# A change to a kernel

A Trainium2 kernel in raw Bass. Each change is traced through the code before it is run; then its result is given, and at the end why.

## The inputs

From the reference program:

~~~python
kernel_name = 'mk_lm_tower_d1_tok_ids1024_r4_de65ca'
~~~

The reference program's inputs, by name, type and shape:

~~~text
x: int32 [128, 128]
L0_tok_weight: float32 [32000, 256]
L0_attn_W_qkv: float32 [256, 768]
L0_attn_qn_w: float32 [256]
L0_attn_kn_w: float32 [256]
L0_attn_W_out: float32 [256, 256]
L0_attn_b_out: float32 [256]
L0_ffn_w_gate: int32 [768, 256]
L0_ffn_w_up: int32 [768, 256]
L0_ffn_w_down: int32 [256, 768]
~~~

## The kernel

This version passes the check below. Parts that the changes do not touch are left out, as marked.

~~~python
from contextlib import ExitStack
import concourse.bass as bass
from concourse import mybir
ALU = mybir.AluOpType
ACT = mybir.ActivationFunctionType
F32 = mybir.dt.float32
F16 = mybir.dt.float16
BF16 = mybir.dt.bfloat16
I32 = mybir.dt.int32
U32 = mybir.dt.uint32
AX_X = mybir.AxisListType.X
P = 128
TILES = 2
BLOCK = 32
HEAD = 16
W_SCALE = 32.0
# ... lines 17 to 20 left out
INT8 = 127.0
EPS_LN = 1e-5
EPS_RMS = 1e-6
EPS_DEN = 1e-6
class Group:
    def __init__(self, pair, offset):
        self.pair, self.offset = pair, offset
    def plus(self, n):
        return Group(self.pair, self.offset + n)
    @property
    def slot(self):
        return self.offset % 2
    @property
    def first(self):
        return isinstance(self.pair, int) and self.offset == 0
    def past(self, n):
        return not isinstance(self.pair, int) or self.offset >= n
    def count(self, per, done=0):
        return self.pair * (2 * per) + (self.offset * per + done)
    def slot_count(self, per, done=0):
        return self.pair * per + (self.offset // 2 * per + done)
def lm_tower(nc, tokens, table, w_qkv, qn_w, kn_w, norm_cols, w_out, b_out, w_gate, w_up, w_down, out):
    N, B = tokens.shape
    VOCAB, D = table.shape
    HID = w_gate.shape[1]
    NG = B // TILES
    C = D // P
    J = HID // P
    NB = TILES * D // BLOCK
    HC = P // HEAD
    TOK = TILES * P
    HB = 3
    KVW = P + HC
    assert J % HB == 0 and N == P and D == 256 and TILES == 2 and B % TILES == 0 and HID % P == 0
    ctx = ExitStack()
    with ctx:
        def sb(name, shape, dt):
            return ctx.enter_context(nc.sbuf_tensor(name, shape, dt))
# ... lines 59 to 67 left out
        wout_h = sb("wout_h", [P, C, D], F16)
        wout_l = sb("wout_l", [P, C, D], F16)
# ... lines 70 to 80 left out
        bias_row = sb("bias_row", [P, D], F32)
# ... lines 82 to 85 left out
        minus_half = sb("minus_half", [P, TILES], F32)
        plus_half = sb("plus_half", [P, TILES], F32)
        eps_ln = sb("eps_ln", [P, TILES], F32)
# ... lines 89 to 99 left out
        h0 = sb("h0", [P, 2, TILES * D], F32)
        stats1 = sb("stats1", [P, TILES, 6], F32)
        mv1 = sb("mv1", [P, TILES, 2], F32)
        var1 = sb("var1", [P, TILES], F32)
        rstd1 = sb("rstd1", [P, TILES], F32)
        xn = sb("xn", [P, TILES * D], F32)
        x_parts = sb("x_parts", [P, 2, C, TILES, P], F16)
        x_t = sb("x_t", [P, 2 * C * TILES, P], F16)
# ... lines 108 to 113 left out
        q_sq = sb("q_sq", [P, C, TOK], F32)
        q_sum = sb("q_sum", [P, TOK], F32)
        q_var = sb("q_var", [P, TILES], F32)
        q_eps = sb("q_eps", [P, TILES], F32)
        kv = sb("kv", [P, TILES, C, KVW], F32)
        den = sb("den", [P, TILES, C, HC], F32)
        rec = sb("rec", [P, TILES, C, HC], F32)
# ... lines 121 to 126 stand in the diff
        var2 = sb("var2", [P, TILES], F32)
        rstd2 = sb("rstd2", [P, TILES], F32)
        yn = sb("yn", [P, TILES * D], F32)
        y_parts = sb("y_parts", [P, 2, C, TILES, P], F16)
        y_t = sb("y_t", [P, 2 * C * TILES, P], F16)
        sg = sb("sg", [P, 2, TOK], F32)
        hid = sb("hid", [P, HB, TOK], F32)
        hid_h = sb("hid_h", [P, J, TOK], F16)
        hid_l = sb("hid_l", [P, J, TOK], F16)
        result = sb("result", [P, 2, TILES * D], F32)
        ps_k = [ps(f"ps_k{t}", [P, 2 * D]) for t in range(TILES)]
        ps_q = ps("ps_q", [P, 2 * D])
        ps_p = ps("ps_p", [P, 2 * D])
        ps_s = ps("ps_s", [P, 2 * D])
        ps_g = [ps(f"ps_g{b}", [P, 2, TOK]) for b in range(2)]
        ps_d = ps("ps_d", [P, TILES, D])
# ... lines 143 to 156 left out
        wout_low = sem("wout_low")
# ... lines 158 to 160 left out
        seen = sem("seen")
# ... lines 162 to 171 left out
        h0_done = sem("h0_done")
# ... lines 173 to 175 left out
        rstd1_done = sem("rstd1_done")
        bias_done = sem("bias_done")
        xn_done = sem("xn_done")
        xt_landed = sem("xt_landed")
        xh_done = sem("xh_done")
        xl_done = sem("xl_done")
        kvp_done = sem("kvp_done")
        q_done = sem("q_done")
# ... lines 184 to 189 left out
        qsq_done = sem("qsq_done")
        qsum_done = sem("qsum_done")
        qss_done = sem("qss_done")
        qvar_done = sem("qvar_done")
        qeps_done = sem("qeps_done")
# ... lines 195 to 197 left out
        den_done = sem("den_done")
        rec_done = sem("rec_done")
        on_done = sem("on_done")
        ot_landed = sem("ot_landed")
        oh_done = sem("oh_done")
        ol_done = sem("ol_done")
        proj_done = sem("proj_done")
        h1_done = sem("h1_done")
        stats2_done = sem("stats2_done")
        mv2_done = sem("mv2_done")
        var2_done = sem("var2_done")
        rstd2_done = sem("rstd2_done")
        yn_done = sem("yn_done")
        yt_landed = sem("yt_landed")
        yh_done = sem("yh_done")
        yl_done = sem("yl_done")
        gu_done = sem("gu_done")
        sg_done = sem("sg_done")
        hid_done = sem("hid_done")
        hh_done = sem("hh_done")
        hl_done = sem("hl_done")
        down_done = sem("down_done")
        res_done = sem("res_done")
        stored = [sem(f"stored_{s}") for s in range(2)]
        out_v = out.rearrange("(g t p) d -> g p t d", t=TILES, p=P)
        def parts(ap):
            v = ap.rearrange("p (n c t) e -> p n c (t e)", n=2, c=C)
            return v[:, 0], v[:, 1]
        def by_chunk(ap):
            return ap.rearrange("p (t c e) -> p c t e", t=TILES, c=C)
        def chunks(ap):
            return ap.rearrange("p (c e) -> p c e", c=C)
# ... lines 230 to 245 stand in the diff
            sp.dma_start(idx_all[:, :], tokens).then_inc(idx_landed, 16)
            sp.dma_start(norm_row[:, 0, :], qn_w.partition_broadcast(P)).then_inc(small_landed, 16)
            sp.dma_start(norm_row[:, 1, :], kn_w.partition_broadcast(P)).then_inc(small_landed, 16)
            sp.dma_start(norm_col[:, :, :], norm_cols).then_inc(small_landed, 16)
            sp.dma_start(bias_row[:, :], b_out.partition_broadcast(P)).then_inc(small_landed, 16)
            sp.dma_start(wqkv_f[:, :, :], w_qkv.rearrange("(c p) n -> p c n", p=P)).then_inc(wqkv_landed, 16)
            for t in range(TILES):
                sp.wait_ge(rows_landed[0][t], 16)
            sp.dma_start(wout_f[:, :, :], w_out.rearrange("(c p) n -> p c n", p=P)).then_inc(wout_landed, 16)
            sp.dma_start(gate_i[:, :, :], w_gate.rearrange("(c p) n -> p c n", p=P)).then_inc(ffn_landed, 16)
            sp.dma_start(up_i[:, :, :], w_up.rearrange("(c p) n -> p c n", p=P)).then_inc(ffn_landed, 16)
            sp.dma_start(down_i[:, :, :], w_down.rearrange("(j p) n -> p j n", p=P)).then_inc(ffn_landed, 16)
            def transpose(dst, src, landed):
# ... lines 259 to 284 stand in the diff
        @block.gpsimd
        def _(pool):
            pool.memset(heads[:, :, :], 1.0).then_inc(set_pool, 1)
            pool.memset(ones_col[:, :], 1.0).then_inc(set_pool, 1)
            pool.memset(minus_half[:, :], -0.5).then_inc(set_pool, 1)
            pool.memset(plus_half[:, :], 0.5).then_inc(set_pool, 1)
            pool.memset(eps_ln[:, :], EPS_LN).then_inc(set_pool, 1)
            pool.memset(eps_k[:, :], EPS_RMS * W_SCALE ** 2).then_inc(set_pool, 1)
# ... lines 293 to 295 left out
            pool.wait_ge(set_pool, 7)
# ... lines 297 to 304 stand in the diff
                                       ALU.subtract).then_inc(hl_done, 1)
                def gather(t):
                    pool.indirect_dma_start(
# ... lines 308 to 317 stand in the diff
                    cols = m.count(TILES)
                    if isinstance(cols, int):
                        src = idx_all[:, cols:cols + TILES]
                    else:
                        src = idx_all[:, bass.ds(cols, TILES)]
                    for t in range(TILES):
# ... lines 324 to 336 stand in the diff
                    pool.wait_ge(var1_done, q.count(1, 1))
# ... lines 338 to 345 stand in the diff
                        pool.wait_ge(xs_done, m.count(1, -1))
                if attn:
                    pool.wait_ge(ssq_done, a.count(TILES, TILES))
                    pool.tensor_tensor(k_var[:, :], k_ssq[:, :], eps_k[:, :], ALU.add).then_inc(kvar_done, 1)
                    pool.wait_ge(kvar_done, a.count(1, 1))
                    if a.past(1):
                        pool.wait_ge(kvps_done, a.count(TILES))
# ... lines 353 to 365 stand in the diff
                        pool.wait_ge(pow2_done, n.count(1))
                        pool.wait_ge(shifted_done, n.count(1))
# ... lines 368 to 390 stand in the diff
            for c in range(C):
                act.wait_ge(wqkv_scaled, 2 * c + 2)
# ... lines 393 to 400 stand in the diff
                                   accum_out=k_ssq[:, t:t + 1]).then_inc(ssq_done, 1)
                def k_relu_tile(t):
                    if a.past(1):
                        act.wait_ge(kvps_done, a.count(TILES, t + 1 - TILES))
                    act.activation(k_relu[:, t, :], ps_k[t][:, 0:D], ACT.Relu).then_inc(kr_done, 1)
                def v_tile(t):
                    act.wait_ge(beta_done, a.count(1, 1))
# ... lines 408 to 416 stand in the diff
                    act.wait_ge(hid_done, fg.count(J, j + 1))
                    if fg.past(1):
                        act.wait_ge(down_done, fg.count(J, j + 1 - J))
# ... lines 420 to 438 stand in the diff
                        act.wait_ge(qsum_done, a.count(1))
                    act.activation(q_sq[:, :, :], ps_q[:, :].rearrange("p (c n) -> p c n", c=C),
                                   ACT.Square).then_inc(qsq_done, 1)
                    v_tile(0)
                    v_tile(1)
                    if a.past(1):
# ... lines 445 to 447 left out
                    if a.first:
                        act.wait_ge(ffn_landed, 48)
# ... lines 450 to 463 stand in the diff
                        act.wait_ge(proj_done, a.count(1))
                    for t in range(TILES):
# ... lines 466 to 481 stand in the diff
            done = [0]
# ... lines 483 to 487 left out
            chain(dve.tensor_scalar(sign_row[:, :, :], norm_row[:, :, :], 0.0, 2.0 * W_SCALE, ALU.is_ge, ALU.mult))
            chain(dve.tensor_scalar(sign_row[:, :, :], sign_row[:, :, :], -W_SCALE, None, ALU.add))
            chain(dve.tensor_tensor(norm_abs[:, :], norm_col[:, 0, :], norm_col[:, 1, :], ALU.mult))
            chain(dve.tensor_scalar(norm_neg[:, :], norm_abs[:, :], -1.0, None, ALU.mult))
# ... lines 492 to 498 left out
            def low_weights():
                for c in range(C):
                    dve.wait_ge(wqkv_high, c + 1)
                    dve.tensor_tensor(wqkv_l[:, c, :], wqkv_f[:, c, :], wqkv_h[:, c, :],
                                      ALU.subtract).then_inc(wqkv_low, 1)
                dve.wait_ge(wout_high, 1)
                dve.scalar_tensor_tensor(wout_l[:, :, :], wout_f[:, :, :], W_SCALE, wout_h[:, :, :],
                                         ALU.mult, ALU.subtract).then_inc(wout_low, 1)
            def masks():
                dve.wait_ge(set_pool, SET_POOL)
                for c in range(C):
                    dve.tensor_scalar(kv_mask[:, c, :], heads[:, :, :].rearrange("p h e -> p (h e)"),
# ... lines 511 to 518 stand in the diff
                        dve.wait_ge(hl_done, fg.count(J, j + 1 - HB))
                    dve.scalar_tensor_tensor(hid[:, j % HB, :], ps_g[j % 2][:, 1, :], 0.5 / INT8, sg[:, j % 2, :],
                                             ALU.mult, ALU.mult).then_inc(hid_done, 1)
                def kv_out(t):
                    if a.first and t == 0:
                        dve.wait_ge(masks_ready, 2 * C)
                    dve.wait_ge(kvps_done, a.count(TILES, t + 1))
                    if a.past(1):
                        dve.wait_ge(o_done, a.count(TILES, t + 1 - TILES))
                    src = ps_kv[t][:, 0:C * (P + 1)].rearrange("p (c e) -> p c e", c=C)
                    dve.tensor_tensor(kv[:, t, :, 0:P], src[:, :, 0:P], kv_mask[:, :, :], ALU.mult).then_inc(kv_done, 1)
                    dve.tensor_tensor(kv[:, t, :, P:KVW], src[:, :, P:P + 1].to_broadcast([P, C, HC]),
                                      sum_mask[:, :, :], ALU.mult).then_inc(kv_done, 1)
                def normaliser(t):
                    dve.wait_ge(o_done, a.count(TILES, t + 1))
                    src = ps_o[t][:, 0:C * KVW].rearrange("p (c e) -> p c e", c=C)
                    dve.tensor_scalar(den[:, t, :, :], src[:, :, P:KVW], q_eps[:, t:t + 1], None,
                                      ALU.add).then_inc(den_done, 1)
                def inverse(t):
                    dve.wait_ge(den_done, a.count(TILES, t + 1))
                    dve.reciprocal(rec[:, t, :, :], den[:, t, :, :]).then_inc(rec_done, 1)
                def normalise(t):
                    if a.past(1):
                        dve.wait_ge(ol_done, a.count(TILES, t + 1 - TILES))
                    dve.wait_ge(rec_done, a.count(TILES, t + 1))
                    src = ps_o[t][:, 0:C * KVW].rearrange("p (c e) -> p c e", c=C)
                    dve.tensor_tensor(on[:, t, :].rearrange("p (c h e) -> p c h e", c=C, h=HC),
                                      src[:, :, 0:P].rearrange("p c (h e) -> p c h e", h=HC),
                                      rec[:, t, :, :].unsqueeze(3).to_broadcast([P, C, HC, HEAD]),
                                      ALU.mult).then_inc(on_done, 1)
                def attention_low(t):
# ... lines 550 to 571 stand in the diff
                        dve.bn_stats(stats1[:, t, :], h0[:, q.slot, t * D:(t + 1) * D]).then_inc(stats1_done, 1)
                    dve.wait_ge(stats1_done, q.count(TILES, TILES))
                    dve.sem_inc(seen, 1)
                    for t in range(TILES):
# ... lines 576 to 620 stand in the diff
                        dve.wait_ge(xs_done, n.count(1))
                    dve.reciprocal(inv_scale[:, :], scale[:, :]).then_inc(inv_done, 1)
# ... lines 623 to 650 stand in the diff
                                      ALU.bitwise_and).then_inc(pow2_done, 1)
                    dve.wait_ge(pow2_done, n.count(1, 1))
                    if n.past(1):
                        dve.wait_ge(grid_done, n.count(1))
                    dve.tensor_scalar(magic[:, :], pow2[:, :], MIN_POW, TO_ULP, ALU.max, ALU.mult).then_inc(magic_done, 1)
# ... lines 656 to 678 stand in the diff
            pe.wait_ge(set_pool, SET_POOL)
            def high_products(dst, x, w_h, w_l):
                for c in range(C):
                    pe.matmul(dst, *order(x, w_h, c), start=(c == 0), stop=False)
                    pe.matmul(dst, *order(x, w_l, c), start=False, stop=False)
            def low_products(dst, x, w_h):
                for c in range(C):
                    last = pe.matmul(dst, *order(x, w_h, c), start=False, stop=(c == C - 1))
# ... lines 687 to 694 stand in the diff
                            pe.wait_ge(kv_done, a.count(2 * TILES))
                    else:
                        if a.past(1):
                            pe.wait_ge(on_done, a.count(TILES))
                    xt = [lambda c, s=s: s[:, c, t * P:(t + 1) * P] for s in parts(x_t[:, :, :])]
                    w = [lambda c, s=s: s[:, c, D:3 * D] for s in (wqkv_h, wqkv_l)]
                    if t == 0:
                        if a.first:
                            pe.wait_ge(wqkv_low, C)
                        pe.wait_ge(xt_landed, a.count(16, 16))
                    high_products(ps_k[t][:, :], xt[0], w[0], w[1])
                    low_products(ps_k[t][:, :], xt[1], w[0]).then_inc(kvp_done, 1)
                def down(fg, j):
                    pe.wait_ge(hl_done, fg.count(J, j + 1))
                    if j == 0:
                        if fg.past(1):
                            pe.wait_ge(res_done, fg.count(1))
                    for t in range(TILES):
                        for n, part in enumerate((hid_h, hid_l)):
                            last = pe.matmul(ps_d[:, t, :], part[:, j, t * P:(t + 1) * P], down_w[:, j, :],
                                             start=(j == 0 and t == 0 and n == 0),
# ... lines 716 to 727 stand in the diff
                                last = pe.matmul(ps_g[j % 2][:, m, :], w[:, c, j * P:(j + 1) * P], part[:, c, :],
                                                 start=(n == 0 and m == 0 and c == 0),
                                                 stop=(n == 1 and m == 1 and c == C - 1), skip_group_check=True)
                    last.then_inc(gu_done, 1)
                def kv_product(t):
                    pe.wait_ge(v_done, a.count(TILES, t + 1))
                    for c in range(C):
                        last = pe.matmul(ps_kv[t][:, c * (P + 1):(c + 1) * (P + 1)],
                                         k_relu[:, t, c * P:(c + 1) * P], v_aug[:, t, c, :], start=True, stop=True)
                    last.then_inc(kvps_done, 1)
                def attend(t):
# ... lines 739 to 741 left out
                    for c in range(C):
                        last = pe.matmul(ps_o[t][:, c * KVW:(c + 1) * KVW], q_relu[:, c, t * P:(t + 1) * P],
                                         kv[:, t, c, :], start=True, stop=True)
                    last.then_inc(o_done, 1)
# ... lines 746 to 751 stand in the diff
                        w = [lambda c, s=s: s[:, c, m * P:(m + 1) * P] for s in (wqkv_h, wqkv_l)]
                        xt = [lambda c, s=s: s[:, c, :] for s in parts(x_t[:, :, :])]
                        high_products(ps_q[:, m * TOK:(m + 1) * TOK], xt[0], w[0], w[1])
# ... lines 755 to 762 stand in the diff
                    kv_product(0)
                    kv_product(1)
                if attn:
                    if a.past(1):
                        pe.wait_ge(h1_done, a.count(1))
                    pe.wait_ge(qsum_done, a.count(1, 1))
                    for t in range(TILES):
                        last = pe.matmul(ps_p[:, t:t + 1], q_sum[:, t * P:(t + 1) * P], ones_col[:, :],
                                         start=True, stop=True)
                    last.then_inc(qss_done, 1)
                    attend(0)
# ... lines 774 to 806 stand in the diff
# ... lines 807 to 835 left out
~~~

## The check

Each version is built for the chip and then run in the instruction-level simulator with its race detector on. The run must end, and the outputs must be finite and agree with the reference within bounds. A version can fail by a data race, a semaphore race, a deadlock, NaN or inf, wrong values, a read of memory that it has not written, or a refusal by the build. The simulator fills memory that was never written with NaN and refuses most reads of bytes that still belong to an earlier tile.

## Change 1, to the kernel above

~~~diff
--- before.py
+++ after.py
@@ -121,6 +121,7 @@
         on = sb("on", [P, TILES, D], F32)
         o_parts = sb("o_parts", [P, 2, C, TILES, P], F16)
         o_t = sb("o_t", [P, 2 * C * TILES, P], F16)
+        h0_bias = sb("h0_bias", [P, TILES * D], F32)
         h1 = sb("h1", [P, 2, TILES * D], F32)
         stats2 = sb("stats2", [P, TILES, 6], F32)
         mv2 = sb("mv2", [P, TILES, 2], F32)
@@ -230,16 +231,16 @@
         blocks = lambda ap: ap.rearrange("p (b e) -> p b e", e=BLOCK)
         def spread(ap):
             return ap.unsqueeze(2).to_broadcast([P, NB, BLOCK])
-        FIRST_LOOP, LAST_LOOP = 3, NG - 5
+        FIRST_LOOP, LAST_LOOP = 4, NG - 5
         PAIRS = (LAST_LOOP - FIRST_LOOP + 1) // 2
         def run(eng, step):
             for g in range(-4, FIRST_LOOP):
-                step(Group(0, g), True, g + 3 >= 0, g + 2 >= 0, g + 1 >= 0, g >= 0, g >= 1)
+                step(Group(0, g), True, g >= -3, g >= -2, g >= -1, g >= 0, g >= 1, g >= 2)
             with eng.Fori(0, PAIRS) as pair:
                 for o in range(2):
-                    step(Group(pair, FIRST_LOOP + o), True, True, True, True, True, True)
-            for g in range(FIRST_LOOP + 2 * PAIRS, NG + 1):
-                step(Group(0, g), g + 4 < NG, g + 3 < NG, g + 2 < NG, g + 1 < NG, g < NG, True)
+                    step(Group(pair, FIRST_LOOP + o), True, True, True, True, True, True, True)
+            for g in range(FIRST_LOOP + 2 * PAIRS, NG + 2):
+                step(Group(0, g), g + 4 < NG, g + 3 < NG, g + 2 < NG, g + 1 < NG, g < NG, g - 1 < NG, True)
         block = ctx.enter_context(nc.Block())
         @block.sync
         def _(sp):
@@ -259,26 +260,26 @@
                 sp.sem_inc(transposing, 1)
                 sp.dma_start_transpose(dst[:, :, :], src[:, :, :, :, :].rearrange("p n c t e -> p (n c t e)")
                                        ).then_inc(landed, 16)
-            def step(g, load, quant, norm, attn, ffn, tail):
-                q, a, f, b = g.plus(2), g.plus(1), g, g.plus(-1)
-                if ffn:
-                    sp.wait_ge(yl_done, f.count(TILES, TILES))
-                    transpose(y_t, y_parts, yt_landed)
+            def step(g, load, quant, norm, attn, proj, ffn, tail):
+                q, a, f, c = g.plus(2), g.plus(1), g, g.plus(-2)
                 if norm:
                     sp.wait_ge(xl_done, q.count(1, 1))
                     transpose(x_t, x_parts, xt_landed)
-                if attn:
-                    sp.wait_ge(ol_done, a.count(TILES, TILES))
-                    transpose(o_t, o_parts, ot_landed)
                 if tail:
-                    sp.wait_ge(res_done, b.count(1, 1))
-                    row = b.count(1)
-                    src = result[:, b.slot, :].rearrange("p (t d) -> p t d", t=TILES)
+                    sp.wait_ge(res_done, c.count(1, 1))
+                    row = c.count(1)
+                    src = result[:, c.slot, :].rearrange("p (t d) -> p t d", t=TILES)
                     if isinstance(row, int):
                         dst = out_v[row]
                     else:
                         dst = out_v[bass.ds(row, 1)].rearrange("g p t d -> (g p) t d")
-                    sp.dma_start(dst, src).then_inc(stored[b.slot], 16)
+                    sp.dma_start(dst, src).then_inc(stored[c.slot], 16)
+                if attn:
+                    sp.wait_ge(ol_done, a.count(TILES, TILES))
+                    transpose(o_t, o_parts, ot_landed)
+                if proj:
+                    sp.wait_ge(yl_done, f.count(TILES, TILES))
+                    transpose(y_t, y_parts, yt_landed)
             run(sp, step)
             for s in range(2):
                 sp.wait_ge(stored[s], 16 * (NG // 2))
@@ -297,8 +298,8 @@
             pool.affine_select(out=heads[:, :, :], in_=heads[:, :, :], compare_op=ALU.is_ge, fill=0.0,
                                base=HEAD - 1, pattern=[[HEAD, HC], [0, HEAD]], channel_multiplier=-1).then_inc(set_pool, 1)
             pool.wait_ge(idx_landed, 16)
-            def step(g, load, quant, norm, attn, ffn, tail):
-                m, n, q, a, f, b = g.plus(4), g.plus(3), g.plus(2), g.plus(1), g, g.plus(-1)
+            def step(g, load, quant, norm, attn, proj, ffn, tail):
+                m, n, q, a, f, b, c = (g.plus(i) for i in (4, 3, 2, 1, 0, -1, -2))
                 def low_part(fg, j):
                     pool.wait_ge(hh_done, fg.count(J, j + 1))
                     pool.tensor_tensor(hid_l[:, j, :], hid[:, j % HB, :], hid_h[:, j, :],
@@ -308,10 +309,12 @@
                         raw[:, m.slot, t * D:(t + 1) * D], None, table,
                         bass.IndirectOffsetOnAxis(ap=idx_now[:, m.slot, t:t + 1].bitcast(U32), axis=0),
                     ).then_inc(rows_landed[m.slot][t], 16)
+                if tail:
+                    low_part(c, 4)
                 if norm:
                     pool.wait_ge(grid_done, q.count(1, 1))
                     if q.past(2):
-                        pool.wait_ge(h1_done, q.count(1, -1))
+                        pool.wait_ge(bias_done, q.count(1, -1))
                     pool.tensor_tensor(blocks(h0[:, q.slot, :]), blocks(grid[:, :]), spread(scale[:, :]),
                                        ALU.mult).then_inc(h0_done, 1)
                 if load:
@@ -324,13 +327,8 @@
                         if m.past(2):
                             pool.wait_ge(rows_landed[m.slot][t], m.slot_count(16))
                     pool.tensor_copy(idx_now[:, m.slot, :], src).then_inc(idx_staged, 1)
-                if ffn:
-                    pool.wait_ge(mv2_done, f.count(TILES, TILES))
-                    pool.tensor_tensor(var2[:, :], mv2[:, :, 1], eps_ln[:, :], ALU.add).then_inc(var2_done, 1)
-                    pool.wait_ge(var2_done, f.count(1, 1))
-                    if f.past(1):
-                        pool.wait_ge(yn_done, f.count(TILES))
-                    pool.tensor_tensor(rstd2[:, :], var2[:, :], minus_half[:, :], ALU.pow).then_inc(rstd2_done, 1)
+                if tail:
+                    low_part(c, 5)
                 if norm:
                     pool.wait_ge(mv1_done, q.count(TILES, TILES))
                     pool.tensor_tensor(var1[:, :], mv1[:, :, 1], eps_ln[:, :], ALU.add).then_inc(var1_done, 1)
@@ -338,8 +336,6 @@
                     if q.past(1):
                         pool.wait_ge(xn_done, q.count(TILES))
                     pool.tensor_tensor(rstd1[:, :], var1[:, :], minus_half[:, :], ALU.pow).then_inc(rstd1_done, 1)
-                if tail:
-                    low_part(b, 5)
                 if load:
                     pool.wait_ge(idx_staged, m.count(1, 1))
                     if m.past(2):
@@ -353,13 +349,6 @@
                     pool.tensor_tensor(v_aug[:, :, :, P], k_var[:, :].unsqueeze(2).to_broadcast([P, TILES, C]),
                                        minus_half[:, 0:1].unsqueeze(2).to_broadcast([P, TILES, C]),
                                        ALU.pow).then_inc(beta_done, 1)
-                if load:
-                    gather(0)
-                if attn:
-                    pool.wait_ge(qvar_done, a.count(1, 1))
-                    if a.past(1):
-                        pool.wait_ge(den_done, a.count(TILES))
-                    pool.tensor_tensor(q_eps[:, :], q_var[:, :], plus_half[:, :], ALU.pow).then_inc(qeps_done, 1)
                 if quant:
                     pool.wait_ge(inv_done, n.count(1, 1))
                     if n.past(1):
@@ -368,23 +357,35 @@
                     pool.tensor_tensor(blocks(xs[:, :]), blocks(raw[:, n.slot, :]), spread(inv_scale[:, :]),
                                        ALU.mult).then_inc(xs_done, 1)
                 if load:
-                    gather(1)
-                if ffn:
-                    low_part(f, 0)
-                    low_part(f, 1)
+                    gather(0)
                 if quant:
                     pool.wait_ge(magic_done, n.count(1, 1))
                     pool.tensor_tensor(shifted[:, :], xs[:, :], magic[:, :], ALU.add).then_inc(shifted_done, 1)
+                if attn:
+                    pool.wait_ge(qvar_done, a.count(1, 1))
+                    if a.past(1):
+                        pool.wait_ge(den_done, a.count(TILES))
+                    pool.tensor_tensor(q_eps[:, :], q_var[:, :], plus_half[:, :], ALU.pow).then_inc(qeps_done, 1)
+                if load:
+                    gather(1)
+                if proj:
+                    pool.wait_ge(mv2_done, f.count(TILES, TILES))
+                    pool.tensor_tensor(var2[:, :], mv2[:, :, 1], eps_ln[:, :], ALU.add).then_inc(var2_done, 1)
+                    pool.wait_ge(var2_done, f.count(1, 1))
+                    if f.past(1):
+                        pool.wait_ge(yn_done, f.count(TILES))
+                    pool.tensor_tensor(rstd2[:, :], var2[:, :], minus_half[:, :], ALU.pow).then_inc(rstd2_done, 1)
                 if ffn:
-                    low_part(f, 2)
-                    low_part(f, 3)
+                    low_part(b, 0)
                 if quant:
                     pool.wait_ge(shifted_done, n.count(1, 1))
                     if n.past(1):
                         pool.wait_ge(h0_done, n.count(1))
                     pool.tensor_tensor(grid[:, :], shifted[:, :], magic[:, :], ALU.subtract).then_inc(grid_done, 1)
                 if ffn:
-                    low_part(f, 4)
+                    low_part(b, 1)
+                    low_part(b, 2)
+                    low_part(b, 3)
             run(pool, step)
         @block.scalar
         def _(act):
@@ -393,8 +394,8 @@
                 act.activation(wqkv_h[:, c, :], wqkv_f[:, c, :], ACT.Copy).then_inc(wqkv_high, 1)
             act.wait_ge(wout_landed, 16)
             act.activation(wout_h[:, :, :], wout_f[:, :, :], ACT.Copy, scale=W_SCALE).then_inc(wout_high, 1)
-            def step(g, load, quant, norm, attn, ffn, tail):
-                q, a, f, b = g.plus(2), g.plus(1), g, g.plus(-1)
+            def step(g, load, quant, norm, attn, proj, ffn, tail):
+                q, a, f, b, c = (g.plus(i) for i in (2, 1, 0, -1, -2))
                 def k_square(t):
                     act.wait_ge(kvp_done, a.count(TILES, t + 1))
                     act.activation(sq_junk[:, t, :], ps_k[t][:, 0:D], ACT.Square, scale=D ** -0.5,
@@ -408,9 +409,9 @@
                     act.activation(v_aug[:, t, :, 0:P], ps_k[t][:, D:2 * D].rearrange("p (c e) -> p c e", c=C),
                                    ACT.Copy, scale=v_aug[:, t, 0, P:P + 1]).then_inc(v_done, 1)
                 def hidden(j):
-                    act.wait_ge(gu_done, f.count(J, j + 1))
-                    if f.past(1) or j >= 2:
-                        act.wait_ge(hid_done, f.count(J, j + 1 - 2))
+                    act.wait_ge(gu_done, b.count(J, j + 1))
+                    if b.past(1) or j >= 2:
+                        act.wait_ge(hid_done, b.count(J, j + 1 - 2))
                     act.activation(sg[:, j % 2, :], ps_g[j % 2][:, 0, :], ACT.Silu,
                                    scale=1.0 / INT8).then_inc(sg_done, 1)
                 def high_part(fg, j):
@@ -420,19 +421,18 @@
                     act.activation(hid_h[:, j, :], hid[:, j % HB, :], ACT.Copy).then_inc(hh_done, 1)
                 if attn:
                     k_square(0)
+                    k_relu_tile(0)
                 if tail:
-                    high_part(b, 5)
-                if attn:
-                    k_relu_tile(0)
+                    high_part(c, 5)
+                if attn:
                     k_square(1)
                     k_relu_tile(1)
-                if ffn:
-                    if f.past(1):
-                        act.wait_ge(yt_landed, f.count(16))
-                        act.wait_ge(gu_done, f.count(J))
-                    for t in range(TILES):
-                        act.wait_ge(yn_done, f.count(TILES, t + 1))
-                        act.activation(y_parts[:, 0, :, t, :], chunks(yn[:, t * D:(t + 1) * D]), ACT.Copy).then_inc(yh_done, 1)
+                if norm:
+                    act.wait_ge(xn_done, q.count(TILES, TILES))
+                    if q.past(1):
+                        act.wait_ge(xt_landed, q.count(16))
+                        act.wait_ge(q_done, q.count(1))
+                    act.activation(x_parts[:, 0], by_chunk(xn[:, :]), ACT.Copy).then_inc(xh_done, 1)
                 if attn:
                     act.wait_ge(q_done, a.count(1, 1))
                     if a.past(1):
@@ -450,14 +450,6 @@
                         act.activation(gate_w[:, :, :], gate_i[:, :, :], ACT.Copy).then_inc(ffn_w_ready, 1)
                         act.activation(up_w[:, :, :], up_i[:, :, :], ACT.Copy).then_inc(ffn_w_ready, 1)
                         act.activation(down_w[:, :, :], down_i[:, :, :], ACT.Copy).then_inc(ffn_w_ready, 1)
-                if norm:
-                    act.wait_ge(xn_done, q.count(TILES, TILES))
-                    if q.past(1):
-                        act.wait_ge(xt_landed, q.count(16))
-                        act.wait_ge(q_done, q.count(1))
-                    act.activation(x_parts[:, 0], by_chunk(xn[:, :]), ACT.Copy).then_inc(xh_done, 1)
-                if ffn:
-                    hidden(0)
                 if attn:
                     if a.past(1):
                         act.wait_ge(ot_landed, a.count(16))
@@ -466,16 +458,25 @@
                         act.wait_ge(on_done, a.count(TILES, t + 1))
                         act.activation(o_parts[:, 0, :, t, :], chunks(on[:, t, :]), ACT.Copy).then_inc(oh_done, 1)
                 if ffn:
-                    high_part(f, 0)
+                    hidden(0)
                     hidden(1)
-                    high_part(f, 1)
+                    high_part(b, 0)
+                if proj:
+                    if f.past(1):
+                        act.wait_ge(yt_landed, f.count(16))
+                        act.wait_ge(gu_done, f.count(J))
+                    for t in range(TILES):
+                        act.wait_ge(yn_done, f.count(TILES, t + 1))
+                        act.activation(y_parts[:, 0, :, t, :], chunks(yn[:, t * D:(t + 1) * D]), ACT.Copy).then_inc(yh_done, 1)
+                if ffn:
+                    high_part(b, 1)
                     hidden(2)
+                    high_part(b, 2)
                     hidden(3)
-                    high_part(f, 2)
+                    high_part(b, 3)
                     hidden(4)
-                    high_part(f, 3)
+                    high_part(b, 4)
                     hidden(5)
-                    high_part(f, 4)
             run(act, step)
         @block.vector
         def _(dve):
@@ -511,8 +512,8 @@
                                       norm_abs[:, c:c + 1], None, ALU.mult).then_inc(masks_ready, 1)
                     dve.tensor_scalar(sum_mask[:, c, :], heads[:, :, 0], norm_abs[:, c:c + 1], None,
                                       ALU.mult).then_inc(masks_ready, 1)
-            def step(g, load, quant, norm, attn, ffn, tail):
-                n, q, a, f, b = g.plus(3), g.plus(2), g.plus(1), g, g.plus(-1)
+            def step(g, load, quant, norm, attn, proj, ffn, tail):
+                n, q, a, f, b, c = (g.plus(i) for i in (3, 2, 1, 0, -1, -2))
                 def hidden(fg, j):
                     dve.wait_ge(sg_done, fg.count(J, j + 1))
                     if fg.past(1) or j >= HB:
@@ -550,22 +551,8 @@
                     dve.wait_ge(oh_done, a.count(TILES, t + 1))
                     dve.tensor_tensor(o_parts[:, 1, :, t, :], chunks(on[:, t, :]), o_parts[:, 0, :, t, :],
                                       ALU.subtract).then_inc(ol_done, 1)
-                if ffn:
-                    dve.wait_ge(proj_done, f.count(1, 1))
-                    dve.wait_ge(bias_done, f.count(1, 1))
-                    dve.scalar_tensor_tensor(h1[:, f.slot, :], ps_p[:, :], W_SCALE ** -2, h0[:, f.slot, :],
-                                             ALU.mult, ALU.add).then_inc(h1_done, 1)
-                    dve.wait_ge(h1_done, f.count(1, 1))
-                    for t in range(TILES):
-                        dve.bn_stats(stats2[:, t, :], h1[:, f.slot, t * D:(t + 1) * D]).then_inc(stats2_done, 1)
-                    if f.past(1):
-                        dve.wait_ge(var2_done, f.count(1))
-                    dve.wait_ge(stats2_done, f.count(TILES, TILES))
-                    dve.sem_inc(seen, 1)
-                    for t in range(TILES):
-                        dve.bn_aggr(mv2[:, t, :], stats2[:, t, :]).then_inc(mv2_done, 1)
                 if tail:
-                    hidden(b, 5)
+                    hidden(c, 5)
                 if norm:
                     dve.wait_ge(h0_done, q.count(1, 1))
                     for t in range(TILES):
@@ -576,45 +563,26 @@
                         dve.bn_aggr(mv1[:, t, :], stats1[:, t, :]).then_inc(mv1_done, 1)
                     if q.first:
                         masks()
-                if ffn:
-                    dve.wait_ge(rstd2_done, f.count(1, 1))
-                    if f.past(1):
-                        dve.wait_ge(yl_done, f.count(TILES))
-                    for t in range(TILES):
-                        dve.tensor_scalar(yn[:, t * D:(t + 1) * D], h1[:, f.slot, t * D:(t + 1) * D],
-                                          mv2[:, t, 0:1], rstd2[:, t:t + 1], ALU.subtract,
-                                          ALU.mult).then_inc(yn_done, 1)
-                    for t in range(TILES):
-                        dve.wait_ge(yh_done, f.count(TILES, t + 1))
-                        dve.tensor_tensor(y_parts[:, 1, :, t, :], chunks(yn[:, t * D:(t + 1) * D]),
-                                          y_parts[:, 0, :, t, :], ALU.subtract).then_inc(yl_done, 1)
-                if norm:
-                    dve.wait_ge(rstd1_done, q.count(1, 1))
-                    if q.past(1):
-                        dve.wait_ge(xh_done, q.count(1))
-                        dve.wait_ge(xl_done, q.count(1))
-                    for t in range(TILES):
-                        dve.tensor_scalar(xn[:, t * D:(t + 1) * D], h0[:, q.slot, t * D:(t + 1) * D],
-                                          mv1[:, t, 0:1], rstd1[:, t:t + 1], ALU.subtract,
-                                          ALU.mult).then_inc(xn_done, 1)
                 if quant:
                     for t in range(TILES):
                         dve.wait_ge(rows_landed[n.slot][t], n.slot_count(16, 16))
                     dve.tensor_reduce(amax[:, :], blocks(raw[:, n.slot, :]), AX_X, ALU.max,
                                       apply_absolute_value=True).then_inc(amax_done, 1)
-                if attn:
-                    dve.wait_ge(qsq_done, a.count(1, 1))
-                    if a.past(1):
-                        dve.wait_ge(qss_done, a.count(1))
-                    dve.tensor_tensor(q_sum[:, :], q_sq[:, 0, :], q_sq[:, 1, :], ALU.add).then_inc(qsum_done, 1)
                 if quant:
                     dve.wait_ge(amax_done, n.count(1, 1))
                     if n.past(1):
                         dve.wait_ge(h0_done, n.count(1))
                     dve.tensor_scalar(scale[:, :], amax[:, :], 1.0 / MAX_VAL, 2.0 ** -126, ALU.mult,
                                       ALU.max).then_inc(scale_done, 1)
-                if attn:
-                    kv_out(0)
+                if norm:
+                    dve.wait_ge(rstd1_done, q.count(1, 1))
+                    if q.past(1):
+                        dve.wait_ge(xh_done, q.count(1))
+                        dve.wait_ge(xl_done, q.count(1))
+                    for t in range(TILES):
+                        dve.tensor_scalar(xn[:, t * D:(t + 1) * D], h0[:, q.slot, t * D:(t + 1) * D],
+                                          mv1[:, t, 0:1], rstd1[:, t:t + 1], ALU.subtract,
+                                          ALU.mult).then_inc(xn_done, 1)
                 if quant:
                     dve.wait_ge(scale_done, n.count(1, 1))
                     if n.past(1):
@@ -623,28 +591,19 @@
                     if n.first:
                         scale_wqkv(0)
                 if attn:
-                    kv_out(1)
-                if attn:
-                    dve.wait_ge(qss_done, a.count(1, 1))
-                    dve.tensor_scalar(q_var[:, :], ps_p[:, 0:TILES], EPS_DEN ** 2 / D,
-                                      EPS_DEN ** 2 * EPS_RMS * W_SCALE ** 2, ALU.mult, ALU.add).then_inc(qvar_done, 1)
-                    dve.wait_ge(qeps_done, a.count(1, 1))
-                    normaliser(0)
-                    inverse(0)
-                    normaliser(1)
-                    normalise(0)
-                    inverse(1)
-                    normalise(1)
-                    attention_low(0)
-                if ffn:
-                    hidden(f, 0)
-                if attn:
-                    attention_low(1)
+                    dve.wait_ge(qsq_done, a.count(1, 1))
+                    if a.past(1):
+                        dve.wait_ge(qss_done, a.count(1))
+                    dve.tensor_tensor(q_sum[:, :], q_sq[:, 0, :], q_sq[:, 1, :], ALU.add).then_inc(qsum_done, 1)
                 if norm:
                     dve.wait_ge(xh_done, q.count(1, 1))
                     dve.tensor_tensor(x_parts[:, 1], by_chunk(xn[:, :]), x_parts[:, 0], ALU.subtract).then_inc(xl_done, 1)
-                if ffn:
-                    hidden(f, 1)
+                if tail:
+                    dve.wait_ge(down_done, c.count(J, J))
+                    if c.past(2):
+                        dve.wait_ge(stored[c.slot], c.slot_count(16))
+                    dve.scalar_tensor_tensor(result[:, c.slot, :], ps_d[:, :, :].rearrange("p t d -> p (t d)"),
+                                             2.0 / INT8, h1[:, c.slot, :], ALU.mult, ALU.add).then_inc(res_done, 1)
                 if quant:
                     dve.wait_ge(xs_done, n.count(1, 1))
                     dve.tensor_scalar(pow2[:, :].bitcast(I32), xs[:, :].bitcast(I32), EXPONENT, None,
@@ -656,23 +615,70 @@
                     if n.first:
                         scale_wqkv(1)
                         low_weights()
+                if proj:
+                    dve.wait_ge(proj_done, f.count(1, 1))
+                    dve.wait_ge(bias_done, f.count(1, 1))
+                    if f.past(2):
+                        dve.wait_ge(res_done, f.count(1, -1))
+                    dve.scalar_tensor_tensor(h1[:, f.slot, :], ps_p[:, :], W_SCALE ** -2, h0_bias[:, :],
+                                             ALU.mult, ALU.add).then_inc(h1_done, 1)
+                if attn:
+                    kv_out(0)
+                    kv_out(1)
+                if attn:
+                    dve.wait_ge(qss_done, a.count(1, 1))
+                    dve.tensor_scalar(q_var[:, :], ps_p[:, 0:TILES], EPS_DEN ** 2 / D,
+                                      EPS_DEN ** 2 * EPS_RMS * W_SCALE ** 2, ALU.mult, ALU.add).then_inc(qvar_done, 1)
+                if attn:
+                    dve.wait_ge(h0_done, a.count(1, 1))
+                    if a.past(1):
+                        dve.wait_ge(h1_done, a.count(1))
+                    dve.tensor_tensor(h0_bias[:, :].rearrange("p (t d) -> p t d", t=TILES),
+                                      h0[:, a.slot, :].rearrange("p (t d) -> p t d", t=TILES),
+                                      bias_row[:, :].unsqueeze(1).to_broadcast([P, TILES, D]),
+                                      ALU.add).then_inc(bias_done, 1)
+                if proj:
+                    dve.wait_ge(h1_done, f.count(1, 1))
+                    for t in range(TILES):
+                        dve.bn_stats(stats2[:, t, :], h1[:, f.slot, t * D:(t + 1) * D]).then_inc(stats2_done, 1)
+                    if f.past(1):
+                        dve.wait_ge(var2_done, f.count(1))
+                    dve.wait_ge(stats2_done, f.count(TILES, TILES))
+                    dve.sem_inc(seen, 1)
+                    for t in range(TILES):
+                        dve.bn_aggr(mv2[:, t, :], stats2[:, t, :]).then_inc(mv2_done, 1)
+                if attn:
+                    dve.wait_ge(qeps_done, a.count(1, 1))
+                    normaliser(0)
+                    inverse(0)
+                    normaliser(1)
+                    normalise(0)
+                    inverse(1)
+                    normalise(1)
                 if ffn:
-                    hidden(f, 2)
-                if tail:
-                    dve.wait_ge(down_done, b.count(J, J))
-                    if b.past(2):
-                        dve.wait_ge(stored[b.slot], b.slot_count(16))
-                    dve.scalar_tensor_tensor(result[:, b.slot, :], ps_d[:, :, :].rearrange("p t d -> p (t d)"),
-                                             2.0 / INT8, h1[:, b.slot, :], ALU.mult, ALU.add).then_inc(res_done, 1)
+                    hidden(b, 0)
+                if attn:
+                    attention_low(0)
+                    attention_low(1)
+                if proj:
+                    dve.wait_ge(rstd2_done, f.count(1, 1))
+                    if f.past(1):
+                        dve.wait_ge(yl_done, f.count(TILES))
+                    for t in range(TILES):
+                        dve.tensor_scalar(yn[:, t * D:(t + 1) * D], h1[:, f.slot, t * D:(t + 1) * D],
+                                          mv2[:, t, 0:1], rstd2[:, t:t + 1], ALU.subtract,
+                                          ALU.mult).then_inc(yn_done, 1)
                 if ffn:
-                    hidden(f, 3)
-                if attn:
-                    dve.wait_ge(xn_done, a.count(TILES, TILES))
-                    rows = h0[:, a.slot, :].rearrange("p (t d) -> p t d", t=TILES)
-                    dve.tensor_tensor(rows, rows, bias_row[:, :].unsqueeze(1).to_broadcast([P, TILES, D]),
-                                      ALU.add).then_inc(bias_done, 1)
+                    hidden(b, 1)
+                if proj:
+                    for t in range(TILES):
+                        dve.wait_ge(yh_done, f.count(TILES, t + 1))
+                        dve.tensor_tensor(y_parts[:, 1, :, t, :], chunks(yn[:, t * D:(t + 1) * D]),
+                                          y_parts[:, 0, :, t, :], ALU.subtract).then_inc(yl_done, 1)
                 if ffn:
-                    hidden(f, 4)
+                    hidden(b, 2)
+                    hidden(b, 3)
+                    hidden(b, 4)
             run(dve, step)
         @block.tensor
         def _(pe):
@@ -687,8 +693,8 @@
                 return last
             def order(x, w, c):
                 return (w(c), x(c)) if x(c).shape[1] == TOK else (x(c), w(c))
-            def step(g, load, quant, norm, attn, ffn, tail):
-                a, f, b = g.plus(1), g, g.plus(-1)
+            def step(g, load, quant, norm, attn, proj, ffn, tail):
+                a, f, b, e = g.plus(1), g, g.plus(-1), g.plus(-2)
                 def project_kv(t):
                     if t == 0:
                         if a.past(1):
@@ -716,12 +722,12 @@
                                              stop=(j == J - 1 and t == TILES - 1 and n == 1), skip_group_check=True)
                     last.then_inc(down_done, 1)
                 def gate_up(j):
-                    if f.past(1) or j >= 2:
-                        pe.wait_ge(hid_done, f.count(J, j + 1 - 2))
-                    if f.first and j == 0:
+                    if b.past(1) or j >= 2:
+                        pe.wait_ge(hid_done, b.count(J, j + 1 - 2))
+                    if b.first and j == 0:
                         pe.wait_ge(ffn_w_ready, 3)
                     if j == 0:
-                        pe.wait_ge(yt_landed, f.count(16, 16))
+                        pe.wait_ge(yt_landed, b.count(16, 16))
                     for n, part in enumerate(parts(y_t[:, :, :])):
                         for m, w in enumerate((gate_w, up_w)):
                             for c in range(C):
@@ -746,6 +752,9 @@
                 if attn:
                     project_kv(0)
                     project_kv(1)
+                if tail:
+                    down(e, 4)
+                if attn:
                     if a.past(1):
                         pe.wait_ge(qr_done, a.count(1))
                     for m in range(C):
@@ -755,8 +764,18 @@
                         last = low_products(ps_q[:, m * TOK:(m + 1) * TOK], xt[1], w[0])
                     last.then_inc(q_done, 1)
                 if tail:
-                    down(b, 1)
-                    down(b, 2)
+                    down(e, 5)
+                if proj:
+                    pe.wait_ge(qvar_done, f.count(1, 1))
+                    pe.wait_ge(ot_landed, f.count(16, 16))
+                    if f.first:
+                        pe.wait_ge(wout_low, 1)
+                    w = [lambda c, s=s: s[:, c, :] for s in (wout_h, wout_l)]
+                    for t in range(TILES):
+                        ot = [lambda c, s=s: s[:, c, t * P:(t + 1) * P] for s in parts(o_t[:, :, :])]
+                        high_products(ps_p[:, t * D:(t + 1) * D], ot[0], w[0], w[1])
+                        last = low_products(ps_p[:, t * D:(t + 1) * D], ot[1], w[0])
+                    last.then_inc(proj_done, 1)
                 if attn:
                     if a.past(1):
                         pe.wait_ge(on_done, a.count(TILES, 1 - TILES))
@@ -774,33 +793,15 @@
                     attend(1)
                 if ffn:
                     gate_up(0)
-                if tail:
+                    gate_up(1)
+                    gate_up(2)
+                    down(b, 0)
+                    gate_up(3)
+                    down(b, 1)
+                    gate_up(4)
+                    down(b, 2)
+                    gate_up(5)
                     down(b, 3)
-                if ffn:
-                    gate_up(1)
-                if tail:
-                    down(b, 4)
-                if ffn:
-                    gate_up(2)
-                if tail:
-                    down(b, 5)
-                if ffn:
-                    gate_up(3)
-                    down(f, 0)
-                    gate_up(4)
-                if attn:
-                    pe.wait_ge(qvar_done, a.count(1, 1))
-                    pe.wait_ge(ot_landed, a.count(16, 16))
-                    if a.first:
-                        pe.wait_ge(wout_low, 1)
-                    w = [lambda c, s=s: s[:, c, :] for s in (wout_h, wout_l)]
-                    for t in range(TILES):
-                        ot = [lambda c, s=s: s[:, c, t * P:(t + 1) * P] for s in parts(o_t[:, :, :])]
-                        high_products(ps_p[:, t * D:(t + 1) * D], ot[0], w[0], w[1])
-                        last = low_products(ps_p[:, t * D:(t + 1) * D], ot[1], w[0])
-                    last.then_inc(proj_done, 1)
-                if ffn:
-                    gate_up(5)
             run(pe, step)
 def kernel(**inputs):
     import numpy as np
~~~

### Trace

1. The hunks, in order.
 - `h0_bias` is added: [P, 512] fp32, 2 KiB per partition.
 - `run`: `FIRST_LOOP` goes from 3 to 4. `step` gains a `proj` flag, `ffn` moves to g >= 1 and `tail` to g >= 2. The epilogue runs to NG + 1.
 - SP: the order becomes x transpose, store of `c` = g-2, o transpose, y transpose.
 - Pool: `low_part` of `c` (4, 5) and of `b` (0..3), `var2`/`rstd2` under `proj`, and `bias_done` in place of `h1_done` as the guard on `h0`.
 - ACT: `y_parts` high moves from right after `k_relu_tile(1)` to after `hidden(0)`, `hidden(1)`, `high_part(b, 0)`. `hidden` now uses `b`.
 - DVE: `h1` reads `h0_bias`; result, stats2, yn and the low parts are reordered.
 - PE: `proj` of `f` comes before the attention products; `gate_up` uses `b`; `down` is split over `b` and `e` = g-2.

2. Roles at step g: m = g+4, n = g+3, q = g+2, a = g+1, f = g, b = g-1, c = e = g-2. The calls with j = 0..5 cover one group, so J = 6. `count(per, done)` with pair 0 is offset·per + done. Thus group f = 1 gives `f.count(J)` = 6, and b = 0 gives `b.count(J, j + 1 - 2)` = j - 1.

3. `h0_bias`: who writes it before `h1` reads it? In the step with a = 0 (g = -1), DVE waits `h0_done` and writes `h0[:, a.slot, :]` plus `bias_row`, incrementing `bias_done`. At g = 0, `h1` waits `bias_done` >= 1. The next write, for a = 1, waits `h1_done` >= 1, which comes earlier in the same step on DVE. All three operands are SBUF fp32, legal for VectorE. Written before read, and not overwritten early.

4. `h0` slot: Pool writes group q into the slot of q-2 = f after `bias_done` >= q-1, so the bias read of f has completed. The xn read of f finished by Pool's wait `xn_done, q.count(TILES)` one step earlier. The `h1` read no longer touches `h0`, so replacing the `h1_done` guard loses nothing.

5. `h1` slot: `if f.past(2): dve.wait_ge(res_done, f.count(1, -1))`. At f = 2 this asks for 1, the result of group 0. At g = 2 the tail has c = 0 and its result stands earlier in DVE's list, so the increment is reachable.

6. `ps_p` is shared by the q sums and the projection. At step g, PE's projection waits `qvar_done` for f, which DVE gave one step earlier. The q sums of a then wait `h1_done, a.count(1)`, the read of f's projection. DVE issues `h1` before its wait on `qss_done`. No two engines meet in the bank, and the order has no cycle: `h1` needs only `proj_done` and `bias_done`.

7. `hid_h` and `hid`: `high_part(b, 4)` needs `down` of group c at j = 4. PE issues `down(e, 4)` right after `project_kv`, and it needs `hl_done` for c at j = 4, Pool's first item. `low_part(c, 5)` needs ACT's `high_part(c, 5)`, which needs DVE's first item `hidden(c, 5)`; its `sg` came at the end of the previous ACT step. These chains all reach back to finished work.

8. `y_parts` and `y_t`: `y_t` is now read by `gate_up` of b in the same step in which f's y is transposed into it. Does anything protect `y_t`? ACT has `if f.past(1): act.wait_ge(yt_landed, f.count(16))` and `act.wait_ge(gu_done, f.count(J))` before writing `y_parts`. The transpose follows through `yh_done`, `yl_done`. So the overwrite is guarded: all six `gate_up(b, ·)` must finish first. The question becomes whether they can finish while ACT stands at that wait.

9. Follow g = 1, so f = 1, b = 0, a = 2; `ffn` is true (g >= 1), `proj` is true, `tail` is false. ACT's list after the attention items:
 - `hidden(0)`, `hidden(1)`, `high_part(b, 0)`
 - the proj block with `gu_done` >= 6
 - then `high_part(b, 1)`, `hidden(2)`, and so on.

 PE's list: `gate_up(0)`, `gate_up(1)`, `gate_up(2)`, `down(b, 0)`, `gate_up(3)`, `down(b, 1)`, `gate_up(4)`, and so on. `gate_up` has `if b.past(1) or j >= 2: pe.wait_ge(hid_done, b.count(J, j + 1 - 2))`: j = 2 needs 1, j = 3 needs 2, j = 4 needs 3, j = 5 needs 4.

10. Count what is available. Before the wait ACT issues two `sg` results, so `sg_done` is at most 2. DVE's `hidden(fg, j)` waits `sg_done, fg.count(J, j + 1)`, so `hid_done` is at most 2. `gate_up(4)` needs 3 and cannot start, so `gu_done` is at most 4. ACT needs 6.
 The third `sg` comes from `hidden(2)`, which stands after the wait in ACT's program. No other line increments `sg_done`, `hid_done` or `gu_done` in the printed code.

11. Could group 0's increments come from an earlier step? At g = 0 `ffn` is false (g >= 1), so `gate_up` has not run at all, and `gu_done` starts g = 1 at 0. In the old order the block stood in the step after the one that ran group f-1's `gate_up`, so the threshold was already in reach.
 PE may stop even sooner: `down(b, 1)` waits for `hl_done` >= 2, which needs `high_part(b, 1)`, also behind ACT's wait. `gu_done` therefore stays at 4 at most either way.

12. The rest of the machine at that point: DVE passes `hidden(b, 0)`, yn and `hidden(b, 1)`, then waits `yh_done` for f, which ACT never gives. Pool waits at `low_part(b, 1)` on `hh_done`, also from ACT. SP waits on `yl_done`. Nobody can release the cycle ACT → `gu_done` → PE → `hid_done` → DVE → `sg_done` → ACT.

13. Weighing: the cycle at g = 1 lies in the unrolled prologue, rests only on counts and in-order engine programs, and holds on every schedule. The new access `h0_bias` and the moved `ps_p` and `h0` guards close. The SBUF total cannot be formed from the printed lines, but growth is 2 KiB. The forecast is that the run hangs at the first step that has both `proj` for f = 1 and `ffn` for b = 0.

Verdict before the run: it deadlocks (chance of passing: 2 in 100).

### Result

The version deadlocked.

~~~text
DeadlockException: Deadlock detected!
simulate(): machine quiescent with 47 timeline(s) still parked — deadlock:
  core 0 I-1865: parked on SemWait { wait: SyncWait { sync_type: semaphore, id: 169, ant_name: Some("yh_done"), wait_mode: sem_ge_imm, wait_value: Some(3), wait_reg: None }, receive_overhead_ns: 7 }
  core 0 I-2917: parked on SemWait { wait: SyncWait { sync_type: semaphore, id: 175, ant_name: Some("hl_done"), wait_mode: sem_ge_imm, wait_value: Some(2), wait_reg: None }, receive_overhead_ns: 29 }
[cut]
~~~

## Trying a fix

Steps 9 to 12 found it: `yh_done` 3 is DVE's wait for f = 1, `hl_done` 2 is PE's `down(b, 1)`; the message is cut. ACT's `gu_done` wait protects only `y_t`, so SP can carry it before the transpose; `yt_landed` covers `y_parts`.

~~~diff
--- before.py
+++ after.py
@@ -280,4 +280,6 @@
                 if proj:
                     sp.wait_ge(yl_done, f.count(TILES, TILES))
+                    if f.past(1):
+                        sp.wait_ge(gu_done, f.count(J))
                     transpose(y_t, y_parts, yt_landed)
             run(sp, step)
@@ -465,5 +467,4 @@
                     if f.past(1):
                         act.wait_ge(yt_landed, f.count(16))
-                        act.wait_ge(gu_done, f.count(J))
                     for t in range(TILES):
                         act.wait_ge(yn_done, f.count(TILES, t + 1))
~~~

ACT can now fill `y_parts` and go on to `high_part(b, 1)` and `hidden(2)`, so all six `gate_up` calls finish. SP's transpose is its last item in the step, and no `gate_up` of b needs it. The next x transpose merely queues behind it. The risk is a second fault in the reordered lists or in left-out lines; the printed chains close for the prologue, loop and epilogue. Chance of passing: 85 in 100.

The patched version passed the check.

The run confirms that the deadlock is gone and that the check finds no race on `y_t` with the guard on SP; the patched version was not run on a chip. The patch cures the fault. The y transpose of f still comes after `gate_up(b, 5)`, as one `y_t` demands; the next step's x transpose queues behind that wait. The two edits were tested only together.

## Why change 1 failed

Each engine takes its list in order, so a wait must not stand ahead of work on the same engine that its increments depend on. The rule is in the code's counts and lists. Before the change `act.wait_ge(gu_done, f.count(J))` was met by products that PE had issued in the step before, and what those needed from ACT stood earlier in ACT's list.

A chip would hang too (not run): the Trainium skill's architecture page gives each engine its own instruction stream, synchronised only through semaphores.

The trace in hindsight. Steps 8 to 11 decided it and hold: the wait asks for six `gu_done`, while ACT still owes the work behind it.

Step 12 closes the loop as "PE → `hid_done` → DVE → `sg_done` → ACT". That dependency is real, through `gate_up(4)`, but it is not where PE parks. PE's list has `down(b, 1)` before `gate_up(4)`, so PE stops in a second loop: ACT → `gu_done` → PE → `hl_done` → Pool → `hh_done` → ACT. Step 11's "PE may stop even sooner" is what happens, and the message settles it.

Step 6's "`h1` needs only `proj_done` and `bias_done`" is false from f = 2 on, where `h1` also waits for `res_done`, as step 5 says; that does not touch the fault. The finding needed nothing from left-out lines beyond J = 6, inferred from the calls. The patched version bears out that no second deadlock lay behind this one.

To carry over. When a software-pipelined stage moves to another step, recount each buffer-reuse wait against the position of the reader's work in the new step: a wait must not precede, on the same engine, instructions that the increments it counts still need.
